# A change to a kernel

A Trainium2 kernel in raw Bass. Each change is traced through the code before it is run; then its result is given, and at the end why.

## The inputs

From the reference program:

~~~python
kernel_name = 'mk_recurrent_d1_jaxref_r8_95ae8a'
_drawn_inputs = setup_inputs
def setup_inputs(seed: int=0):
    np.random.seed(seed)
    _w = jnp.asarray
    def _L0_attn_setup():
        import jax, jax.numpy as jnp
        import numpy as np
        D_MODEL, N_HEADS, LATENT, ROPE = (512, 128, 64, 64)
        HEAD_DIM = D_MODEL // N_HEADS
        B, S = (2, 128)
        key = jax.random.key(seed)
        ks = jax.random.split(key, 9)
        def w(k, i, o):
            return jax.random.normal(k, (i, o), dtype=jnp.float32) * (1.0 / np.sqrt(i))
        return {'x': jax.random.normal(ks[0], (B, S, D_MODEL), dtype=jnp.float32), 'Wq_down': w(ks[1], D_MODEL, LATENT), 'Wq_up': w(ks[2], LATENT, N_HEADS * HEAD_DIM), 'Wq_rope': w(ks[3], D_MODEL, N_HEADS * ROPE), 'Wkv_down': w(ks[4], D_MODEL, LATENT), 'Wk_up': w(ks[5], LATENT, N_HEADS * HEAD_DIM), 'Wv_up': w(ks[6], LATENT, N_HEADS * HEAD_DIM), 'Wk_rope': w(ks[7], D_MODEL, ROPE), 'Wo': w(ks[8], N_HEADS * HEAD_DIM, D_MODEL)}
    _L0_attn_in = _L0_attn_setup()
    def _L0_ffn_setup():
        import jax, jax.numpy as jnp
        import numpy as np
        LORA_SCALING = 1.0 / 2.0
        def _qlora_linear(x, wq, A, B):
            w = jnp.tile(wq, (1, 4))
            base = x @ w.T
            lora = x @ A.T @ B.T
            return base + lora * LORA_SCALING
        key = jax.random.key(seed)
        ks = jax.random.split(key, 10)
        d, h, r = (512, 1376, 2)
        return {'x': jax.random.normal(ks[0], (16, 1, d), dtype=jnp.float32), 'w1q': jax.random.normal(ks[1], (h, d // 4), dtype=jnp.float32) * 0.02, 'a1': jax.random.normal(ks[2], (r, d), dtype=jnp.float32) * 0.02, 'b1': jax.random.normal(ks[3], (h, r), dtype=jnp.float32) * 0.02, 'w3q': jax.random.normal(ks[4], (h, d // 4), dtype=jnp.float32) * 0.02, 'a3': jax.random.normal(ks[5], (r, d), dtype=jnp.float32) * 0.02, 'b3': jax.random.normal(ks[6], (h, r), dtype=jnp.float32) * 0.02, 'w2q': jax.random.normal(ks[7], (d, h // 4), dtype=jnp.float32) * 0.02, 'a2': jax.random.normal(ks[8], (r, h), dtype=jnp.float32) * 0.02, 'b2': jax.random.normal(ks[9], (d, r), dtype=jnp.float32) * 0.02}
    _L0_ffn_in = _L0_ffn_setup()
    _d = {'L0_attn_x': _L0_attn_in['x'], 'L0_attn_Wq_down': _L0_attn_in['Wq_down'], 'L0_attn_Wq_up': _L0_attn_in['Wq_up'], 'L0_attn_Wq_rope': _L0_attn_in['Wq_rope'], 'L0_attn_Wkv_down': _L0_attn_in['Wkv_down'], 'L0_attn_Wk_up': _L0_attn_in['Wk_up'], 'L0_attn_Wv_up': _L0_attn_in['Wv_up'], 'L0_attn_Wk_rope': _L0_attn_in['Wk_rope'], 'L0_attn_Wo': _L0_attn_in['Wo'], 'L0_ffn_w1q': _L0_ffn_in['w1q'], 'L0_ffn_a1': _L0_ffn_in['a1'], 'L0_ffn_b1': _L0_ffn_in['b1'], 'L0_ffn_w3q': _L0_ffn_in['w3q'], 'L0_ffn_a3': _L0_ffn_in['a3'], 'L0_ffn_b3': _L0_ffn_in['b3'], 'L0_ffn_w2q': _L0_ffn_in['w2q'], 'L0_ffn_a2': _L0_ffn_in['a2'], 'L0_ffn_b2': _L0_ffn_in['b2']}
    _x0 = _d['L0_attn_x']
    _d['L0_attn_x'] = jax.random.normal(jax.random.fold_in(jax.random.key(seed), 1), (8, 256, 512), dtype=_x0.dtype)
    del _x0
    return _d
def setup_inputs(seed=0):
    import zlib
    import numpy as np
    out = dict(_drawn_inputs(seed))
    spreads = {}
    factors = {}
    for name, (base, spread) in spreads.items():
        noise = np.random.default_rng([zlib.crc32(name.encode()), seed]).standard_normal(out[name].shape)
        drawn = base * np.exp(spread * noise) if base else spread * noise
        out[name] = jnp.asarray(drawn.astype(out[name].dtype))
    for name, factor in factors.items():
        out[name] = (out[name] * factor).astype(out[name].dtype)
    return out
~~~

## The kernel

This version passes the check below. Parts that the changes do not touch are left out, as marked.

~~~python
import concourse.bass as bass
from concourse import mybir
from contextlib import ExitStack
F32 = mybir.dt.float32
F32R = mybir.dt.float32r
ALU = mybir.AluOpType
ACT = mybir.ActivationFunctionType
AX = mybir.AxisListType
B, S, D = 8, 256, 512
T = B * S
H, HD, LAT, ROPE = 128, 4, 64, 64
KD = D // 128
GH, SH = 16, 4
G, NS = H // GH, GH // SH
PH = 2
G2 = H // (PH * NS)
NBP = B // 2
NT = G2 * NBP
SCALE = float(HD + ROPE) ** -0.5
FF = 1376
RANK = 2
FB = FF // 4
# ... lines 23 to 29 stand in the diff
def region(nc, offset, *tensors):
    ctx = ExitStack()
    with ctx:
        if offset:
            ctx.enter_context(nc.sbuf_tensor(f"below_{tensors[0][0]}", [128, offset // 4], F32))
        return [ctx.enter_context(nc.sbuf_tensor(name, shape, dt)) for name, shape, dt in tensors]
class AttentionSemaphores:
    def __init__(self, sem, ct_lo, w_ready):
        self.ct_lo, self.w_ready = ct_lo, w_ready
# ... lines 39 to 44 left out
def hold(eng, passed, semaphore, value):
    eng.wait_ge(semaphore, value)
    eng.sem_inc(passed, 1)
def wait(eng, semaphore, value):
    if not (isinstance(value, int) and value <= 0):
        eng.wait_ge(semaphore, value)
# ... lines 51 to 54 left out
def tiles_stored(eng, stored, tiles):
    for i in range(NST):
        uses = [u // NST + 1 for u in tiles if u % NST == i]
        if uses:
            eng.wait_ge(stored[i], 16 * max(uses))
def load_c(sp, c_dram, c_in, g, bp, c_loaded):
    for a in range(2):
        sp.dma_start(c_in[64 + 32 * a:96 + 32 * a, :],
                     c_dram[a, bass.ds(32 * g, 32), bp * CH:(bp + 1) * CH]).then_inc(c_loaded, 16)
def load_attention(sp, o_dram, dst, n, c, loaded):
    for kt in range(KD):
        sp.dma_start(dst[:, kt, :],
                     o_dram[4 * kt:4 * kt + 4, :, bass.ds(c * CH, CH)]
                     .rearrange("g (e r) n -> (g e) r n", e=PH)[:, 16 * n:16 * n + 16, :]).then_inc(loaded, 16)
def attn_ffn_layer(nc, x, wq_down, wq_up, wq_rope, wkv_down, wk_up, wv_up, wk_rope, wo,
# ... lines 70 to 75 stand in the diff
    out_tok = out.rearrange("b s d -> (b s) d").rearrange("(n p) d -> p n d", p=128)
    top = ExitStack()
    with top:
        def sb(ctx, name, shape, dt=F32):
            return ctx.enter_context(nc.sbuf_tensor(name, shape, dt))
        def sem(name):
            return top.enter_context(nc.semaphore(name))
        passed = sem("passed")
        stored = [sem(f"tile_stored{i}") for i in range(NST)]
        c_loaded = sem("c_loaded")
        ct_hi = sem("ct_hi")
        ct_lo = sem("ct_lo")
        ct_copy = sem("ct_copy")
        w_staged = [sem(f"w_staged{s}") for s in range(2)]
        w_hi = sem("w_hi")
# ... lines 91 to 96 stand in the diff
            xl = sb(room, "xl", [128, KD, T], F32R)
            probs = sb(room, "probs", [128, NS, 2, 2, PH * S])
            w_stage = sb(room, "w_stage", [128, 2, KD, PH * ROPE])
            wh = sb(room, "wh", [128, NS, KD, PH * ROPE], F32R)
            wl = sb(room, "wl", [128, NS, KD, PH * ROPE], F32R)
            stage = sb(room, "stage", [128, NST, CH])
            sb(room, "behind_stage", [128, 1152])
            ident = sb(room, "ident", [128, 128])
# ... lines 105 to 117 stand in the diff
        def _(sp):
            head, tail, rest = ends[0]
            parts[0](sp, head, tail)
            rest(sp)
        @block.gpsimd
        def _(pool):
            head, tail, rest = ends[1]
            parts[1](pool, head, tail)
# ... lines 126 to 132 left out
        def _(dve):
            head, tail, rest = ends[3]
            parts[3](dve, head, tail)
            rest(dve)
        @block.tensor
        def _(pe):
# ... lines 139 to 153 stand in the diff
        std = sb(ctx, "std", [128, T // 128])
        rs = sb(ctx, "rs", [128, 4, T // 128])
        ws = sb(ctx, "ws", [128, KD, 256])
# ... lines 157 to 159 left out
        uph = sb(ctx, "uph", [128, 3, D], F32R)
        upl = sb(ctx, "upl", [128, 3, D], F32R)
        cs = sb(ctx, "cs", [128, 2, CH], F32R)
# ... lines 163 to 166 left out
        ev = [ctx.enter_context(nc.psum_tensor(f"ev{i}", [128, 512], F32)) for i in range(4)]
# ... lines 168 to 172 left out
        x_loaded = [sem(f"x_loaded{i}") for i in range(NTL + NC - 1)]
# ... lines 174 to 176 left out
        ident_ready = sem("ident_ready")
        ws_hi = sem("ws_hi")
        ws_ready = sem("ws_ready")
        up_hi = sem("up_hi")
        up_lo = sem("up_lo")
        dve_step = sem("dve_step")
# ... lines 183 to 188 stand in the diff
        c_done = sem("c_done")
        kr_done = sem("kr_done")
# ... lines 191 to 194 left out
        ev_done = sem("ev_done")
        act_tiles = sem("act_tiles")
# ... lines 197 to 202 stand in the diff
        def by_launch(t, a, j):
            return t[:, a, :].rearrange("p (g s j r) -> p g s j r", g=G, s=NS, j=2)[:, :, :, j, :]
# ... lines 205 to 208 left out
        def _(sp):
            for i in range(NTL):
                sp.dma_start(x_in[:, i, :], x_tok[:, i, :]).then_inc(x_loaded[i], 16)
            sp.dma_start(ws[:, :, 0:64], wq_down.rearrange("(k p) n -> p k n", p=128)).then_inc(small_loaded, 16)
            sp.dma_start(ws[:, :, 64:128], wkv_down.rearrange("(k p) n -> p k n", p=128)).then_inc(small_loaded, 16)
            sp.dma_start(ws[:, :, 128:192], wk_rope.rearrange("(k p) n -> p k n", p=128)).then_inc(small_loaded, 16)
# ... lines 215 to 217 left out
            sp.dma_start(x_in[:, NTL:2 * NTL, :], x_tok[:, NTL:2 * NTL, :]).then_inc(x_loaded[NTL], 16)
            for a, w_up in enumerate((wq_up, wk_up, wv_up)):
                for lo in (0, 64):
                    sp.dma_start(up_raw[lo:lo + 64, a, :], w_up).then_inc(up_loaded, 16)
            for c in range(2, NC):
                sp.dma_start(x_in[:, c * NTL:(c + 1) * NTL, :],
                             x_tok[:, c * NTL:(c + 1) * NTL, :]).then_inc(x_loaded[NTL + c - 1], 16)
            for s in range(2):
                load_w(sp, w_stage, wq_rope, 0, s, w_staged)
            for c in range(NC):
# ... lines 228 to 230 left out
                for n in range(NE):
                    wait_tile(sp, c * NE + n)
                    i = n % NTL
                    tile = stage[:, (c * NE + n) % NST, :]
# ... lines 235 to 240 stand in the diff
                if c < 2:
                    sp.wait_ge(w_ready, c + 1)
                    load_w(sp, w_stage, wq_rope, 0, c + 2, w_staged)
                if c == 0:
                    tiles_stored(sp, stored, range(2 * NTL))
                    load_c(sp, c_dram, c_in, 0, 0, c_loaded)
# ... lines 247 to 252 stand in the diff
                                    base=0, pattern=[[-1, 128]], channel_multiplier=1).then_inc(ident_ready, 1)
            pool.wait_ge(ident_ready, 1)
# ... lines 255 to 257 left out
            for g in range(2):
                for n in range(3):
                    lo = 192 + 32 * g + 2 * RANK * n
                    nc.gpsimd.tensor_copy(ws[:, :, lo:lo + 2 * RANK], a_raw[:, :, :]).then_inc(a_copied, 1)
            pool.wait_ge(ws_hi, 2)
            pool.wait_ge(xn_ready, NTL)
            nc.gpsimd.tensor_tensor(wsl[:, :, :], ws[:, :, :], wsh[:, :, :], ALU.subtract).then_inc(ws_ready, 1)
            pool.wait_ge(up_hi, 5)
            for a in range(2):
                for j in range(2):
                    nc.gpsimd.tensor_tensor(by_group(upl, a, j), by_launch(up_raw, a, j), by_group(uph, a, j),
# ... lines 269 to 285 stand in the diff
                act.wait_ge(transposed, c * NTL + i + 1)
                nc.scalar.activation(xh[:, :, c * CH + i * 128:c * CH + i * 128 + 128],
                                     tp[i % 2][:, :].rearrange("p (k n) -> p k n", k=KD),
                                     ACT.Copy).then_inc(xh_done, 1)
            def root(c):
                ts = slice(c * NTL, (c + 1) * NTL)
                act.wait_ge(var_ready, c + 1)
                nc.scalar.activation(std[:, ts], var[:, ts], ACT.Sqrt).then_inc(std_ready, 1)
            def chunk(c):
                xs = slice(c * CH, (c + 1) * CH)
                act.wait_ge(c_done, c + 1)
                wait(act, ev_done, c * NE)
                nc.scalar.activation(cs[0:64, 0, :], cp[0:64, :], ACT.Copy).then_inc(c_hi, 1)
                nc.scalar.activation(cs[64:128, 1, :], cp[64:128, :], ACT.Copy).then_inc(c_hi, 1)
                act.wait_ge(kr_done, c + 1)
                nc.scalar.activation(krh[:, xs], kp[0:64, :], ACT.Copy).then_inc(krh_done, 1)
                nc.scalar.activation(lora_raw[:, xs], kp[64:128, :], ACT.Copy).then_inc(lora_done, 1)
                for n in range(NE):
# ... lines 304 to 306 left out
                    if not by_vector(u):
                        act.wait_ge(ev_done, u + 1)
# ... lines 309 to 333 left out
        def _(dve):
# ... lines 335 to 339 left out
            def statistics(c):
                lo, hi = c * NTL, (c + 1) * NTL
                ts = slice(lo, hi)
                for i in range(lo, hi):
                    if c == 0:
                        dve.wait_ge(x_loaded[i], 16)
                    elif i == lo:
                        dve.wait_ge(x_loaded[NTL + c - 1], 16)
                    last = nc.vector.bn_stats(stats[:, i, :], x_in[:, i, :])
                link(last)
                for i in range(lo, hi):
                    last = nc.vector.bn_aggr(mv[:, i, :], stats[:, i, :])
                link(last)
                nc.vector.tensor_scalar(var[:, ts], mv[:, ts, 1], EPS, None, ALU.add).then_inc(var_ready, 1)
                dve.wait_ge(std_ready, c + 1)
                link(nc.vector.reciprocal(rs[:, 0, ts], std[:, ts]))
                link(nc.vector.tensor_tensor(rs[:, 1, ts], rs[:, 0, ts], rs[:, 0, ts], ALU.mult))
                link(nc.vector.tensor_tensor(rs[:, 2, ts], rs[:, 1, ts], var[:, ts], ALU.mult))
                link(nc.vector.tensor_scalar(rs[:, 1, ts], rs[:, 2, ts], -0.5, 1.5, ALU.mult, ALU.add))
                link(nc.vector.tensor_tensor(rs[:, 3, ts], rs[:, 1, ts], rs[:, 0, ts], ALU.mult))
# ... lines 360 to 367 stand in the diff
                xs = slice(c * CH + i * 128, c * CH + i * 128 + 128)
                nc.vector.tensor_tensor(xl[:, :, xs], tp[i % 2][:, :].rearrange("p (k n) -> p k n", k=KD),
                                        xh[:, :, xs], ALU.subtract).then_inc(xl_done, 1)
            def chunk(c):
                xs = slice(c * CH, (c + 1) * CH)
                dve.wait_ge(c_hi, 2 * c + 1)
                nc.vector.tensor_tensor(cs[64:128, 0, :], cp[0:64, :], cs[0:64, 0, :], ALU.subtract).then_inc(c_lo, 1)
                dve.wait_ge(c_hi, 2 * c + 2)
                nc.vector.tensor_tensor(cs[0:64, 1, :], cp[64:128, :], cs[64:128, 1, :], ALU.subtract).then_inc(c_lo, 1)
# ... lines 377 to 380 left out
                for n in range(NE):
                    u = c * NE + n
                    if n % 2 == 1 and n < 2 * NTL and c + 1 < NC:
                        lo_transposed(c + 1, n // 2)
                    if by_vector(u):
                        dve.wait_ge(ev_done, u + 1)
                        if u >= NST:
                            dve.wait_ge(stored[u % NST], 16 * (u // NST))
# ... lines 389 to 394 stand in the diff
                lo_transposed(0, i)
            statistics(1)
            for c in range(NC):
                chunk(c)
                if c == 1:
                    dve.wait_ge(ct_hi, 1)
                    nc.vector.tensor_tensor(kc[64:128, 2 * CH:3 * CH], c_in[64:128, :], kc[64:128, 0:CH],
                                            ALU.subtract).then_inc(ct_lo, 1)
        @block.tensor
        def _(pe):
            def transpose(c, i):
                pe.wait_ge(xn_ready, c * NTL + i + 1)
# ... lines 407 to 413 stand in the diff
                for k in range(KD):
                    for n, xx in enumerate((xh, xl)):
                        nc.tensor.matmul(dst[:, :], wsh[:, k, lo:lo + 128], xx[:, k, xs],
                                         start=(k == 0 and n == 0), stop=False)
                pe.wait_ge(ws_ready, 1)
                for k in range(KD):
                    last = nc.tensor.matmul(dst[:, :], wsl[:, k, lo:lo + 128], xh[:, k, xs],
                                            start=False, stop=(k == KD - 1))
                last.then_inc(done, 1)
            def raise_up(c, n):
# ... lines 424 to 434 stand in the diff
                                     start=False, stop=True).then_inc(ev_done, 1)
            pe.wait_ge(ident_ready, 1)
            for i in range(NTL):
                transpose(0, i)
            for c in range(NC):
                pe.wait_ge(xl_done, (c + 1) * NTL)
                pe.wait_ge(ws_hi, 1)
                wait(pe, c_lo, 2 * c)
                project(c, cp, 0, c_done)
                wait(pe, krl_done, c)
                wait(pe, lora_done, c)
# ... lines 446 to 454 left out
def attention(nc, sb, sem, at_sems, passed, xh, xl, kc, krlh, c_in, probs, w_stage, wh, wl, wq_rope, w_staged, w_hi,
# ... lines 456 to 458 left out
    ctx = ExitStack()
    with ctx:
# ... lines 461 to 471 left out
        st = ctx.enter_context(nc.psum_tensor("st", [128, 2, 2, PH * S], F32))
        sx = ctx.enter_context(nc.psum_tensor("sx", [128, 2, 512], F32))
        pj = ctx.enter_context(nc.psum_tensor("pj", [128, 2 * S], F32))
        ob = ctx.enter_context(nc.psum_tensor("ob", [128, 2, S], F32))
# ... lines 476 to 518 left out
        def sync(sp, head, tail):
# ... lines 520 to 537 left out
            def max_rows(at, k):
                p = (k // 2) % 2
                hold(sp, passed, mrow_ready, at.g * (STEPS // 2) + k // 2 + 1)
                sp.dma_start(slot1[KC:KC + 1, 2 * p:2 * p + 2, :, :, :].bitcast(F32),
                             mrow[:, p, :].bitcast(F32)).then_inc(mrow_in[p], 16)
            def load_v(at, k):
                bp = (k // NS) % NBP
# ... lines 545 to 551 stand in the diff
            def next_content(at, k):
                bp = (k // NS + 1) % NBP
                if at.first and bp:
                    tiles_stored(sp, stored, range(NE * bp, NE * bp + 8))
                load_c(sp, c_dram, c_in, at.g if bp else at.g + 1, bp, c_loaded)
            def store_o(at, k):
                bp = (k // NS) % NBP
# ... lines 559 to 584 left out
        def gpsimd(pool, head, tail):
            def body(at, k):
                s, u = k % NS, at.step(k)
                if at.live(k) and k < STEPS:
                    bp = k // NS
# ... lines 590 to 668 left out
        def vector(dve, head, tail):
# ... lines 670 to 673 left out
            def maxima(at, k, half):
                p, i = (k // 2) % 2, k % 2
                dve.wait_ge(smax_done, 2 * at.step(k) + half + 1)
                lo = 8 * i + 4 * half
                nc.vector.tensor_reduce(mx[:, p, lo:lo + 4], sx[:, :, :].rearrange("p a (b k) -> p (a b) k", b=2),
                                        axis=AX.X, op=ALU.max).then_inc(red_done, 1)
# ... lines 680 to 701 left out
        def tensor(pe, head, tail):
            def values(at, k):
# ... lines 704 to 711 left out
                for kt in range(2):
                    for h in range(2):
                        for e in range(PH):
                            j = 32 * (PH * h + e)
                            last = nc.tensor.matmul(ob[j:j + 32, 0, :], vx[:, s, 2 * h + kt, e, :],
# ... lines 717 to 723 left out
            def scores(at, k, kt):
# ... lines 725 to 732 left out
                for h in range(2):
                    ks = (b + h) * S + kt * 128
                    for n, (kk, q, n_rows) in enumerate(((k1[0:KC + 1, s, h, kt * 128:kt * 128 + 128], slot1, KC + 1),
                                                         (krlh[:, ks:ks + 128], slot2, 128))):
                        last = nc.tensor.matmul(st[:, kt, h, :].rearrange("p (e n) -> p e n", e=PH), kk,
                                                q[0:n_rows, s, :, h, :], start=(n == 0), stop=(n == 1))
                last.then_inc(st_done, 1)
            def row_scores(at, k, half):
# ... lines 741 to 750 left out
                for h in range(2):
                    for qt in range(2):
                        last = nc.tensor.matmul(sx[:, h, qt * S:(qt + 1) * S],
# ... lines 754 to 756 left out
            def project(at, k):
# ... lines 758 to 762 left out
                for c in range(KD):
                    for n, (w, xx) in enumerate(((wh, xh), (wh, xl), (wl, xh))):
                        last = nc.tensor.matmul(pj[:, :], w[:, s, c, :], xx[:, c, ts],
                                                start=(c == 0 and n == 0), stop=(c == KD - 1 and n == 2))
                last.then_inc(proj_done, 1)
            def body(at, k):
# ... lines 769 to 783 left out
                    project(at, k)
                if at.live(k - 1) and k <= STEPS:
# ... lines 786 to 792 stand in the diff
    MT = 11
    LR = 4 * RANK + 4
    PIECE = (32, 32, FR[2] - 64)
    x_raw, = region(nc, 32768, ("x_raw", [128, KD, T], F32))
    a2, = region(nc, 3 * T * 4 + 3 * CH * 4, ("a2", [128, NR, 4, 32], F32))
    lora_hi, = region(nc, AT_CIN, ("lora_hi", [64, CH], F32R))
    den1, = region(nc, AT_CIN, ("den1", [128, CH], F32))
# ... lines 800 to 806 stand in the diff
    hid, hsum, gate, gt, res, xt, z, spare = region(nc, AT_SLOTS, ("hid", [128, 2, 4, CH], F32), ("hsum", [128, 2, CH], F32),
                                             ("gate", [128, 2, CH], F32), ("gt", [128, 2, CH], F32),
                                             ("res", [128, 2, CH], F32), ("xt", [128, 2, CH], F32), ("z", [128, CH], F32R),
                                             ("spare", [128, 8], F32))
    oh, ol = region(nc, AT_PROBS, ("oh", [128, KD, CH], F32R), ("ol", [128, KD, CH], F32R))
    b2_raw = x_raw[:, 3, 3 * CH:]
    b2 = xl[:, 3, 3 * CH:]
    def weight(x, w):
        return x[:, :, w * CH:w * CH + 3 * 128]
    woh, wol, wo_raw = (x[:, :, 2 * CH:3 * CH] for x in (xh, xl, x_raw))
    w2h, w2l, w2_raw = (x[:, 0:NR, 3 * CH:] for x in (xh, xl, x_raw))
    banks = ExitStack()
    with banks:
        gp = [banks.enter_context(nc.psum_tensor(f"gp{i}", [128, CH], F32)) for i in range(2)]
        up = [banks.enter_context(nc.psum_tensor(f"up{i}", [128, CH], F32)) for i in range(2)]
# ... lines 822 to 829 stand in the diff
    lora_copied = sem("lora_copied")
    b_zero = sem("b_zero")
    b_loaded = sem("b_loaded")
# ... lines 833 to 839 stand in the diff
    w13_loaded = [sem(f"w13_loaded{w}") for w in range(2)]
    w13_hi = sem("w13_hi")
# ... lines 842 to 890 left out
    def spread_den(sp):
        for kt in range(KD):
            sp.dma_start(den[:, kt, :], r_dram[32 * kt:32 * kt + 32, :].unsqueeze(1).broadcast_to([32, HD, CH])
                         ).then_inc(den_spread, 16)
    def load_num(sp, c):
        for kt in range(KD):
# ... lines 897 to 902 stand in the diff
            if k == 2:
                sp.wait_ge(b_zero, 1)
            for w, src in enumerate((b1T, b3T)):
# ... lines 906 to 921 left out
        if k == 12:
            sp.wait_ge(at_sems.ct_lo, NT)
            sp.wait_ge(at_sems.o_stored, 32 * (NT - 3))
# ... lines 925 to 950 left out
    def sync_rest(sp):
        def chunk(c):
# ... lines 953 to 965 left out
            if c + 2 < NC:
                sp.wait_ge(recip, c + 4)
                sp.wait_ge(den_spread, (c + 2) * 16 * KD)
                sp.dma_start(r_dram[:, :], den1[:, :]).then_inc(r_stored, 16)
# ... lines 970 to 976 left out
        sp.dma_start(r_dram[:, :], den1[:, :]).then_inc(r_stored, 16)
        sp.wait_ge(at_sems.av_done, NS * NT)
        sp.wait_ge(at_sems.o_stored, 32 * NT)
        for c in range(NC):
# ... lines 981 to 998 stand in the diff
            nc.gpsimd.memset(b13_raw[:, :], 0.0).then_inc(b_zero, 1)
        if k in (4, 8):
            w = k // 4 - 1
            pool.wait_ge(at_sems.proj_done, projected(4 * w + 3))
# ... lines 1003 to 1007 left out
        if k == 16:
            pool.wait_ge(at_sems.proj_done, projected(15))
            nc.gpsimd.memset(a2[:, :, :, :], 0.0).then_inc(ab2_zero, 1)
            nc.gpsimd.memset(b2_raw, 0.0).then_inc(ab2_zero, 1)
    def pool_rest(pool):
        def normalise(c, kt):
# ... lines 1014 to 1016 left out
            nc.gpsimd.tensor_tensor(num[:, kt, :], num[:, kt, :], den[:, kt, :], ALU.mult).then_inc(on_done, 1)
        def chunk(c):
            for i in range(NI):
# ... lines 1020 to 1023 left out
                nc.gpsimd.tensor_tensor(res[:, i % 2, :], res[:, i % 2, :], xt[:, i % 2, :], ALU.add).then_inc(res_done, 1)
        for kt in range(KD):
            normalise(0, kt)
        for c in range(NC):
            chunk(c)
    def act_head(act, k):
        if k in (3, 6, 9, 12):
# ... lines 1031 to 1039 stand in the diff
            i = (9, 13, 15).index(k)
            act.wait_ge(b_loaded, 16 * 30)
            wait(act, b_done, i)
            nc.scalar.activation(b13_hi[:, :], b13_raw[:, 256 * i:256 * i + 256], ACT.Copy, scale=0.5).then_inc(b_hi_done, 1)
# ... lines 1044 to 1055 left out
    def act_rest(act):
        def hi_part(c, r):
            n = FR[r]
            act.wait_ge(hs_step, (c * NR + r) * 3 + 3)
            if r == 0:
                wait(act, y_done, c * NI)
# ... lines 1062 to 1070 left out
        def chunk(c):
            for m in range(MT):
# ... lines 1073 to 1083 left out
                kt = m - first_row(c)
                if 0 <= kt < KD:
                    act.wait_ge(on_done, c * KD + kt + 1)
                    if kt == 0:
                        wait(act, a_done, c * NI)
                    nc.scalar.activation(oh[:, kt, :], num[:, kt, :], ACT.Copy).then_inc(oh_done, 1)
# ... lines 1090 to 1096 left out
            for i in range(NI):
# ... lines 1098 to 1100 left out
                else:
                    wait(act, prod_done, c * NI)
                nc.scalar.activation(gt[:, i % 2, :], yp[i % 2][:, :], ACT.Silu).then_inc(g_done, 1)
# ... lines 1104 to 1121 stand in the diff
            dve.wait_ge(lora_hi_done, c + 1)
            nc.vector.tensor_scalar(lora_raw[:, cs], lora_raw[:, cs], mk[0:64, 0:1], None, ALU.mult).then_inc(lora_masked, 1)
# ... lines 1124 to 1131 stand in the diff
    def vector_tail(dve, k):
        if k in (11, 14, 17):
            i = k // 3 - 3
            cs = slice(256 * i, 256 * i + 256)
            dve.wait_ge(b_hi_done, i + 1)
            nc.vector.tensor_scalar(b13_raw[:, cs], b13_raw[:, cs], mk[:, 2:3], None, ALU.mult).then_inc(b_masked, 1)
            dve.wait_ge(b_masked, i + 1)
            nc.vector.scalar_tensor_tensor(out=b13[:, cs], in0=b13_hi[:, :], scalar=mk[:, 3:4], in1=b13_raw[:, cs],
                                           op0=ALU.mult, op1=ALU.add).then_inc(b_done, 1)
        if k in (9, 10, 12, 13):
# ... lines 1142 to 1144 left out
            nc.vector.tensor_tensor(weight(xl, w)[:, j:j + 2, :], weight(x_raw, w)[:, j:j + 2, :],
                                    weight(xh, w)[:, j:j + 2, :], ALU.subtract).then_inc(w13_lo, 1)
# ... lines 1147 to 1158 left out
    def vector_rest(dve):
# ... lines 1160 to 1186 left out
        def chunk(c):
            for m in range(MT):
# ... lines 1189 to 1195 left out
                if r == 2:
                    lo = 32 * j
# ... lines 1198 to 1206 left out
                kt = m - first_row(c) - 1
# ... lines 1208 to 1233 left out
    def tensor_rest(pe):
        def chunk(c):
            cs = slice(c * CH, (c + 1) * CH)
            banks = (gp, gate_done), (up, up_done)
            def wide(m):
                r, j = m // 4, m % 4
                for w, (dst, done) in enumerate(banks):
# ... lines 1241 to 1243 left out
                    last = nc.tensor.matmul(dst[m % 2][:, :], wide_l, sh[:, cs], start=False, stop=(m % 2 == 1))
                    if m % 2:
                        last.then_inc(done, 1)
            def narrow(m):
                r, j = m // 4, m % 4
                for w, (dst, done) in enumerate(banks):
                    row = 32 * (2 * w + j % 2)
                    lo = 384 * (j // 2) + 128 * r
                    last = nc.tensor.matmul(dst[m % 2][:, :], b13[row:row + LR, lo:lo + 128], lora[row:row + LR, cs],
# ... lines 1253 to 1260 left out
            def low_rank(r):
# ... lines 1262 to 1267 left out
                for j in range(4):
                    last = nc.tensor.matmul(zp[32 * j:32 * j + 32, :], a2[0:n, r, j, :], hid[0:n, r % 2, j, :],
                                            start=(r == 0), stop=(r == NR - 1), tile_position=(0, 32 * j))
                last.then_inc(zmm_done, 1)
            def attn_out(i):
# ... lines 1273 to 1279 left out
                for k in range(KD):
                    for n, (o, w) in enumerate(((oh, woh), (oh, wol), (ol, woh))):
                        last = nc.tensor.matmul(ap[i % 2][:, :], o[:, k, i * 128:(i + 1) * 128], w[:, k, :],
# ... lines 1283 to 1304 left out
            for i in range(NI):
# ... lines 1306 to 1308 left out
                else:
                    wait(pe, g_done, c * NI)
# ... lines 1311 to 1319 left out
        pe.wait_ge(sl_done, NC)
        pe.wait_ge(b_done, 3)
        pe.wait_ge(lora_copied, 16)
        for c in range(NC):
# ... lines 1324 to 1330 stand in the diff
def kernel(**inputs):
    import numpy as _np
# ... lines 1333 to 1345 left out
        elif name in ("Wq_up", "Wk_up"):
# ... lines 1347 to 1359 left out
~~~

## The check

Each version is built for the chip and then run in the instruction-level simulator with its race detector on. The run must end, and the outputs must be finite and agree with the reference within bounds. A version can fail by a data race, a semaphore race, a deadlock, NaN or inf, wrong values, a read of memory that it has not written, or a refusal by the build. The simulator fills memory that was never written with NaN and refuses most reads of bytes that still belong to an earlier tile.

## Change 1, to the kernel above

~~~diff
--- before.py
+++ after.py
@@ -23,7 +23,7 @@
 FR = [128, 128, FB - 256]
 CH = 512
 NC = T // CH
-NE = 12
+NE = 13
 NST = 6
 EPS = 1e-5
 AT_PROBS, AT_W, AT_P, AT_KC, AT_CIN, AT_SLOTS, AT_KX = 65536, 98304, 118784, 136192, 152576, 154624, 195584
@@ -70,6 +70,7 @@
                    w1qT, a1T, b1T, w3qT, a3T, b3T, w2qT, a2T, b2T, out):
     v_dram = nc.dram_tensor("v_scratch", [T, H * HD], F32, kind="Internal").ap()
     c_dram = nc.dram_tensor("c_scratch", [2, H * HD, T], F32, kind="Internal").ap()
+    s_dram = nc.dram_tensor("s_scratch", [128, T], F32, kind="Internal").ap()
     o_dram = nc.dram_tensor("o_scratch", [G2, 64, T], F32, kind="Internal").ap()
     r_dram = nc.dram_tensor("r_scratch", [H, CH], F32, kind="Internal").ap()
     x_tok = x.rearrange("b s d -> (b s) d").rearrange("(n p) d -> p n d", p=128)
@@ -91,6 +92,8 @@
         w_ready = sem("w_ready")
         at_sems = AttentionSemaphores(sem, ct_lo, w_ready)
         lora_raw, = region(nc, AT_KX, ("lora_raw", [64, T], F32))
+        mk, = region(nc, AT_P + 8 * T, ("mk", [128, 8], F32))
+        xn_even, = region(nc, AT_KX + 4 * T, ("xn_even", [128, CH // 128, D], F32))
         room = ExitStack()
         with room:
             xh = sb(room, "xh", [128, KD, T], F32R)
@@ -105,13 +108,13 @@
             kc = sb(room, "kc", [128, T], F32R)
             krlh = sb(room, "krlh", [128, T], F32R)
             c_in = sb(room, "c_in", [128, CH])
-            project_inputs(nc, sb, sem, passed, x_tok, wq_down, wkv_down, wk_rope, a1T, a3T, wv_up, wq_up, wk_up, v_dram, c_dram,
+            project_inputs(nc, sb, sem, passed, x_tok, wq_down, wkv_down, wk_rope, a1T, a3T, wv_up, wq_up, wk_up, v_dram, c_dram, s_dram,
                            xh, xl, kc, krlh, c_in, ident, w_stage, wh, wl, wq_rope, w_staged, w_hi, w_ready, probs, stage,
-                           stored, c_loaded, ct_hi, ct_lo, ct_copy, lora_raw)
+                           stored, c_loaded, ct_hi, ct_lo, ct_copy, lora_raw, mk, xn_even)
             parts = attention(nc, sb, sem, at_sems, passed, xh, xl, kc, krlh, c_in, probs, w_stage, wh, wl, wq_rope,
                               w_staged, w_hi, w_ready, ident, v_dram, c_dram, o_dram, stored, c_loaded, ct_hi, ct_lo,
                               ct_copy)
-        ends = finish(nc, sb, at_sems, passed, sem, x_tok, xh, xl, parts[5], lora_raw, ident, stored, o_dram, r_dram, wo, w1qT, b1T, w3qT,
+        ends = finish(nc, sb, at_sems, passed, sem, x_tok, xh, xl, parts[5], lora_raw, mk, ident, stored, s_dram, o_dram, r_dram, wo, w1qT, b1T, w3qT,
                       b3T, w2qT, a2T, b2T, out_tok)
         block = top.enter_context(nc.Block())
         @block.sync
@@ -139,15 +142,16 @@
             head, tail, rest = ends[4]
             parts[4](pe, head, tail)
             rest(pe)
-def project_inputs(nc, sb, sem, passed, x_tok, wq_down, wkv_down, wk_rope, a1T, a3T, wv_up, wq_up, wk_up, v_dram, c_dram,
+def project_inputs(nc, sb, sem, passed, x_tok, wq_down, wkv_down, wk_rope, a1T, a3T, wv_up, wq_up, wk_up, v_dram, c_dram, s_dram,
                    xh, xl, kc, krlh, c_in, ident, w_stage, wh, wl, wq_rope, w_staged, w_hi, w_ready, probs, stage,
-                   stored, c_loaded, ct_hi, ct_lo, ct_copy, lora_raw):
+                   stored, c_loaded, ct_hi, ct_lo, ct_copy, lora_raw, mk, xn_even):
     NTL = CH // 128
     krh = kc[0:64, :]
     x_in = probs[:, :, :, :, :].rearrange("p a b c n -> p (a b c n)").rearrange("p (t d) -> p t d", d=D)
     ctx = ExitStack()
     with ctx:
-        xn = sb(ctx, "xn", [128, NTL, D])
+        xn = [xn_even, sb(ctx, "xn_odd", [128, NTL, D])]
+        xs_sum = sb(ctx, "xs_sum", [128, NTL, 128])
         stats = sb(ctx, "stats", [128, T // 128, 6])
         mv = sb(ctx, "mv", [128, T // 128, 2])
         var = sb(ctx, "var", [128, T // 128])
@@ -183,6 +187,8 @@
         var_ready = sem("var_ready")
         std_ready = sem("std_ready")
         xn_ready = sem("xn_ready")
+        xs_step = sem("xs_step")
+        m_step = sem("mask_step")
         transposed = sem("transposed")
         xh_done = sem("xh_done")
         xl_done = sem("xl_done")
@@ -197,6 +203,8 @@
         dve_tiles = sem("dve_tiles")
         def by_vector(u):
             return u % NE % 2 == 1 if u // NE == NC - 1 else u % NE in (3, 8)
+        def bank(u):
+            return u % NE % 4
         def wait_tile(eng, u):
             done = sum(by_vector(v) == by_vector(u) for v in range(u + 1))
             eng.wait_ge(dve_tiles if by_vector(u) else act_tiles, done)
@@ -235,6 +243,8 @@
                     if n < 2 * NTL:
                         sp.dma_start(c_dram[n // NTL, 128 * i:128 * i + 128, c * CH:(c + 1) * CH],
                                      tile).then_inc(stored[(c * NE + n) % NST], 16)
+                    elif n == NE - 1:
+                        sp.dma_start(s_dram[:, c * CH:(c + 1) * CH], tile).then_inc(stored[(c * NE + n) % NST], 16)
                     else:
                         sp.dma_start(v_dram[c * CH + 128 * i:c * CH + 128 * i + 128, :],
                                      tile).then_inc(stored[(c * NE + n) % NST], 16)
@@ -247,6 +257,15 @@
             sp.wait_ge(krh_copied, 16 * NC)
         @block.gpsimd
         def _(pool):
+            def blocks_summed(c):
+                pool.wait_ge(xn_ready, (c + 1) * NTL)
+                wait(pool, ev_done, c * NE)
+                for k in range(1, KD):
+                    if k > 1:
+                        pool.wait_ge(xs_step, 3 * c + k - 1)
+                    before = xs_sum[:, :, :] if k > 1 else xn[c % 2][:, :, 0:128]
+                    nc.gpsimd.tensor_tensor(xs_sum[:, :, :], before, xn[c % 2][:, :, 128 * k:128 * k + 128],
+                                            ALU.add).then_inc(xs_step, 1)
             nc.gpsimd.memset(ident[:, :], 0.0).then_inc(zeroed, 1)
             pool.wait_ge(zeroed, 1)
             nc.gpsimd.affine_select(out=ident[:, :], in_=ident[:, :], compare_op=ALU.not_equal, fill=1.0,
@@ -269,17 +288,22 @@
                                             ALU.subtract).then_inc(up_lo, 1)
             nc.gpsimd.tensor_tensor(upl[:, 2, :], up_raw[:, 2, :], uph[:, 2, :], ALU.subtract).then_inc(up_lo, 1)
             pool.wait_ge(up_lo, 5)
+            blocks_summed(0)
             for s in range(NS):
                 pool.wait_ge(w_staged[s % 2], 16 * (s // 2 + 1))
                 nc.gpsimd.tensor_copy(wh[:, s], w_stage[:, s % 2]).then_inc(w_hi, 1)
                 pool.wait_ge(w_hi, s + 1)
                 nc.gpsimd.tensor_tensor(wl[:, s], w_stage[:, s % 2], wh[:, s], ALU.subtract).then_inc(w_ready, 1)
+                if s in (0, 1):
+                    blocks_summed(s + 1)
             pool.wait_ge(w_ready, NS)
             pool.wait_ge(ct_hi, 1)
             c = kc[64:128, :].rearrange("p (i n) -> p i n", i=4)
             for i in (1, 3):
                 nc.gpsimd.tensor_copy(c[:, i, :], c[:, 0, :]).then_inc(ct_copy, 1)
             pool.wait_ge(ct_copy, 2)
+            blocks_summed(NC - 1)
+            pool.wait_ge(xs_step, 3 * NC)
         @block.scalar
         def _(act):
             def hi_transposed(c, i):
@@ -360,8 +384,10 @@
             def normalise(c):
                 for i in range(NTL):
                     n = c * NTL + i
-                    wait(dve, transposed, (c - 1) * NTL + i + 1)
-                    nc.vector.tensor_scalar(xn[:, i, :], x_in[:, n, :], mv[:, n, 0:1], rs[:, 3, n:n + 1],
+                    wait(dve, transposed, (c - 2) * NTL + i + 1)
+                    if i == 0:
+                        wait(dve, xs_step, 3 * (c - 1))
+                    nc.vector.tensor_scalar(xn[c % 2][:, i, :], x_in[:, n, :], mv[:, n, 0:1], rs[:, 3, n:n + 1],
                                             ALU.subtract, ALU.mult).then_inc(xn_ready, 1)
             def lo_transposed(c, i):
                 dve.wait_ge(xh_done, c * NTL + i + 1)
@@ -389,6 +415,18 @@
                         nc.vector.tensor_copy(stage[:, u % NST, :], ev[n % 4][:, :]).then_inc(dve_tiles, 1)
                 if c + 2 < NC:
                     statistics(c + 2)
+            dve.wait_ge(ident_ready, 1)
+            for n, (lo, hi, scale) in enumerate(((8, 12, 1.0), (4, 8, 0.5), (4, 6, 1.0), (2, 4, 0.5))):
+                nc.vector.tensor_reduce(mk[:, 2 * n:2 * n + 1],
+                                        ident[:, :].rearrange("p (j c) -> p j c", j=4)[:, :, lo:hi],
+                                        axis=AX.XY, op=ALU.add).then_inc(m_step, 1)
+                dve.wait_ge(m_step, 3 * n + 1)
+                nc.vector.tensor_scalar(mk[:, 2 * n + 1:2 * n + 2], mk[:, 2 * n:2 * n + 1], -2.0, 1.0,
+                                        ALU.mult, ALU.add).then_inc(m_step, 1)
+                dve.wait_ge(m_step, 3 * n + 2)
+                nc.vector.tensor_scalar(mk[:, 2 * n:2 * n + 1], mk[:, 2 * n:2 * n + 1], scale, None,
+                                        ALU.mult).then_inc(m_step, 1)
+            dve.wait_ge(m_step, 12)
             statistics(0)
             normalise(0)
             for i in range(NTL):
@@ -407,7 +445,7 @@
                 wait(pe, xl_done, c * NTL + i - 1)
                 for k in range(KD):
                     last = nc.tensor.transpose(tp[i % 2][:, k * 128:(k + 1) * 128],
-                                               xn[:, i, k * 128:(k + 1) * 128], ident[:, :])
+                                               xn[c % 2][:, i, k * 128:(k + 1) * 128], ident[:, :])
                 last.then_inc(transposed, 1)
             def project(c, dst, lo, done):
                 xs = slice(c * CH, (c + 1) * CH)
@@ -424,11 +462,16 @@
                 a, i = n // NTL, slice((n % NTL) * 128, (n % NTL) * 128 + 128)
                 u = c * NE + n
                 if u >= 4:
-                    wait_tile(pe, u - 4)
+                    wait_tile(pe, max(v for v in range(u) if bank(v) == bank(u)))
                 if a < 2:
                     nc.tensor.matmul(ev[n % 4][:, :], uph[:, a, i], cs[:, a, :], start=True, stop=False)
                     nc.tensor.matmul(ev[n % 4][:, :], upl[:, a, i], cs[:, a, :],
                                      start=False, stop=True).then_inc(ev_done, 1)
+                elif n == NE - 1:
+                    pe.wait_ge(xs_step, 3 * (c + 1))
+                    for i in range(NTL):
+                        last = nc.tensor.transpose(ev[n % 4][:, 128 * i:128 * i + 128], xs_sum[:, i, :], ident[:, :])
+                    last.then_inc(ev_done, 1)
                 else:
                     nc.tensor.matmul(ev[n % 4][:, :], cs[:, 1, i], uph[:, 2, :], start=True, stop=False)
                     nc.tensor.matmul(ev[n % 4][:, :], cs[:, 1, i], upl[:, 2, :],
@@ -545,7 +588,7 @@
                 if at.live(k - 2 * NS):
                     hold(sp, passed, vx_ready, at.step(k) - NS)
                 if at.first:
-                    tiles_stored(sp, stored, range(NE * bp + 8, NE * bp + NE))
+                    tiles_stored(sp, stored, range(NE * bp + 8, NE * bp + 12))
                 sp.dma_start(v_it[:, bp % 2, :, :],
                              v_dram[bp * CH:(bp + 1) * CH, bass.ds(at.g * (PH * NS * HD), PH * NS * HD)]
                              .rearrange("(n p) d -> p n d", p=128)).then_inc(v_loaded, 16)
@@ -786,7 +829,7 @@
                     row_scores(at, k - 1, 1)
             groups(pe, body, head, tail)
         return sync, gpsimd, scalar, vector, tensor, kx
-def finish(nc, sb, at_sems, passed, sem, x_tok, xh, xl, lora, lora_raw, ident, stored, o_dram, r_dram, wo, w1qT, b1T, w3qT, b3T,
+def finish(nc, sb, at_sems, passed, sem, x_tok, xh, xl, lora, lora_raw, mk, ident, stored, s_dram, o_dram, r_dram, wo, w1qT, b1T, w3qT, b3T,
            w2qT, a2T, b2T, out_tok):
     NR = len(FR)
     NI = CH // 128
@@ -800,7 +843,7 @@
     b13, b13_hi = region(nc, AT_W, ("b13", [128, 768], F32R), ("b13_hi", [128, 256], F32R))
     b13_raw, = region(nc, AT_W, ("b13_raw", [128, 768], F32))
     den, num = region(nc, AT_W + 4096, ("den", [128, KD, CH], F32), ("num", [128, KD, CH], F32))
-    s_raw, sh, mk = region(nc, AT_P, ("s_raw", [128, T], F32), ("sh", [128, T], F32R), ("mk", [128, 8], F32))
+    s_raw, sh = region(nc, AT_P, ("s_raw", [128, T], F32), ("sh", [128, T], F32R))
     sl, = region(nc, AT_P, ("sl", [128, T], F32R))
     hh, hl, zh, zt = region(nc, AT_KC, ("hh", [128, NR, CH], F32R), ("hl", [128, NR, CH], F32R), ("zh", [128, CH], F32R),
                             ("zt", [128, CH], F32))
@@ -822,8 +865,6 @@
         zp = banks.enter_context(nc.psum_tensor("zp", [128, CH], F32))
         yp = [banks.enter_context(nc.psum_tensor("yp", [128, D], F32)), zp]
         ap = [banks.enter_context(nc.psum_tensor(f"ap{i}", [128, D], F32)) for i in range(2)]
-    masks = sem("masks")
-    m_step = sem("mask_step")
     lora_hi_done = sem("lora_hi_done")
     lora_masked = sem("lora_masked")
     lora_done = sem("lora_done")
@@ -833,7 +874,7 @@
     b_hi_done = sem("b_hi_done")
     b_masked = sem("b_masked")
     b_done = sem("b_done")
-    s_step = sem("s_step")
+    s_loaded = sem("s_loaded")
     sh_done = sem("sh_done")
     sl_done = sem("sl_done")
     pad_zero = sem("pad_zero")
@@ -897,6 +938,13 @@
             sp.dma_start(num[:, kt, :],
                          o_dram[4 * kt:4 * kt + 4, :, c * CH:(c + 1) * CH]
                          .rearrange("g (e r) n -> (g e) r n", e=PH)[:, 0:16, :]).then_inc(num_loaded, 16)
+    def sync_head(sp, k):
+        if k == 3:
+            tiles_stored(sp, stored, range(NC * NE))
+        if k in (3, 6, 9, 12):
+            c = k // 3 - 1
+            cs = slice(c * CH, (c + 1) * CH)
+            sp.dma_start(s_raw[:, cs], s_dram[:, cs]).then_inc(s_loaded, 16)
     def sync_tail(sp, k):
         if 2 <= k < 8:
             n, half = (k - 2) // 2, k % 2
@@ -981,18 +1029,6 @@
             chunk(c)
         for i in range(2):
             sp.wait_ge(out_stored[i], 16 * NC * NI // 2)
-    def pool_head(pool, k):
-        if k == 1:
-            tiles_stored(pool, stored, range(NC * NE))
-        if 1 <= k < 15:
-            for n in (2 * k - 2, 2 * k - 1):
-                c, n = n // 7, n % 7
-                cs = slice(c * CH, (c + 1) * CH)
-                terms = [xx[:, kt, cs] for kt in range(KD) for xx in (xh, xl)]
-                if n:
-                    pool.wait_ge(s_step, 7 * c + n)
-                nc.gpsimd.tensor_tensor(s_raw[:, cs], s_raw[:, cs] if n else terms[0], terms[n + 1],
-                                        ALU.add).then_inc(s_step, 1)
     def pool_tail(pool, k):
         if k == 1:
             pool.wait_ge(at_sems.w_ready, NS * G2)
@@ -1031,9 +1067,9 @@
             c = k // 3 - 1
             wait(act, lora_done, c)
             nc.scalar.activation(lora_hi[:, :], lora_raw[:, c * CH:(c + 1) * CH], ACT.Copy).then_inc(lora_hi_done, 1)
-        if k in (5, 9, 13, 15):
-            c = (5, 9, 13, 15).index(k)
-            act.wait_ge(s_step, 7 * c + 7)
+        if k in (5, 8, 11, 14):
+            c = k // 3 - 1
+            act.wait_ge(s_loaded, 16 * c + 16)
             nc.scalar.activation(sh[:, c * CH:(c + 1) * CH], s_raw[:, c * CH:(c + 1) * CH], ACT.Copy).then_inc(sh_done, 1)
     def act_tail(act, k):
         if k in (9, 13, 15):
@@ -1104,18 +1140,6 @@
         for c in range(NC):
             chunk(c)
     def vector_head(dve, k):
-        if k == 2:
-            for n, (lo, hi, scale) in enumerate(((8, 12, 1.0), (4, 8, 0.5), (4, 6, 1.0), (2, 4, 0.5))):
-                nc.vector.tensor_reduce(mk[:, 2 * n:2 * n + 1],
-                                        ident[:, :].rearrange("p (j c) -> p j c", j=4)[:, :, lo:hi],
-                                        axis=AX.XY, op=ALU.add).then_inc(m_step, 1)
-                dve.wait_ge(m_step, 3 * n + 1)
-                nc.vector.tensor_scalar(mk[:, 2 * n + 1:2 * n + 2], mk[:, 2 * n:2 * n + 1], -2.0, 1.0,
-                                        ALU.mult, ALU.add).then_inc(m_step, 1)
-                dve.wait_ge(m_step, 3 * n + 2)
-                nc.vector.tensor_scalar(mk[:, 2 * n:2 * n + 1], mk[:, 2 * n:2 * n + 1], scale, None,
-                                        ALU.mult).then_inc(m_step, 1)
-            dve.wait_ge(m_step, 12)
         if k in (4, 7, 10, 13):
             c = k // 3 - 1
             cs = slice(c * CH, (c + 1) * CH)
@@ -1124,8 +1148,8 @@
             dve.wait_ge(lora_masked, c + 1)
             nc.vector.scalar_tensor_tensor(out=lora[0:64, cs], in0=lora_hi[:, :], scalar=mk[0:64, 1:2],
                                            in1=lora_raw[:, cs], op0=ALU.mult, op1=ALU.add).then_inc(lora_done, 1)
-        if k in (6, 11, 14, 15):
-            c = (6, 11, 14, 15).index(k)
+        if k in (6, 9, 12, 15):
+            c = k // 3 - 2
             cs = slice(c * CH, (c + 1) * CH)
             dve.wait_ge(sh_done, c + 1)
             nc.vector.tensor_tensor(sl[:, cs], s_raw[:, cs], sh[:, cs], ALU.subtract).then_inc(sl_done, 1)
@@ -1324,7 +1348,7 @@
             chunk(c)
     def nothing(eng, k):
         pass
-    return ((nothing, sync_tail, sync_rest), (pool_head, pool_tail, pool_rest), (act_head, act_tail, act_rest),
+    return ((sync_head, sync_tail, sync_rest), (nothing, pool_tail, pool_rest), (act_head, act_tail, act_rest),
             (vector_head, vector_tail, vector_rest), (nothing, nothing, tensor_rest))
 _INS = ["x", "Wq_down", "Wq_up", "Wq_rope", "Wkv_down", "Wk_up", "Wv_up", "Wk_rope", "Wo"]
 _FFN = ["w1q", "a1", "b1", "w3q", "a3", "b3", "w2q", "a2", "b2"]
~~~

### Trace

1. Hunks in order.
- `NE` goes from 12 to 13; tile index u, slot u % 6, `stored` and `ev_done` counts shift.
- New DRAM `s_dram` [128, T].
- `mk` and `xn_even` become early regions. `xn` becomes two buffers, and `xs_sum` [128, 4, 128] is added.
- New semaphore `xs_step`, with `m_step` moved here from `finish`; new `bank(u)`.
- SP stores tile 12 to `s_dram`.
- Pool gains `blocks_summed`, called four times.
- `normalise` has new waits.
- The mask code moves to the start of DVE's project phase.
- PE reads `xn[c % 2]`, waits by bank, and transposes `xs_sum`.
- `load_v` waits for tiles 8..11.
- In `finish`, `pool_head` goes. `sync_head` loads `s_raw` at k = 3, 6, 9, 12. Act casts at 5, 8, 11, 14 and DVE subtracts at 6, 9, 12, 15. `s_step` becomes `s_loaded`.

2. Space. `lora_raw` takes 195584..203776 and `xn_even` takes 203776..211968. The Trainium skill's SBUF page gives about 208 KiB usable, so about 900 bytes remain. `mk` lies at 118784 + 16384 = 135168..135200. `stage` ends at 131072 and `behind_stage` at 135680, so it sits in the unused filler, where it lay before. In the project context the known growth is `xs_sum`, 2048 bytes. The visible tensors from 154624, with `wsh` and `wsl` taken at `ws` size, come to about 194500, under 195584. Some allocations are left out, so the total cannot be closed exactly; nothing printed overflows.

3. Masks. `dve.wait_ge(ident_ready, 1)` precedes the read of `ident`. Each of four rounds increments `m_step` three times, with waits at 3n+1 and 3n+2, and 12 at the end. Only the DVE is shown reading `mk` later. Does anything overwrite it first? `s_raw` and `sh` cover 118784..135168 and end exactly where `mk` begins. Closed by those offsets.

4. Double-buffered `xn`. c = 0 and 1 have no effective wait. c = 2 writes `xn[0]` after `transposed` ≥ i+1 and `xs_step` ≥ 3, when PE and Pool have finished chunk 0. c = 3 waits for `transposed` ≥ 4+i+1 and `xs_step` ≥ 6. Pool reads after `xn_ready` ≥ 4(c+1). Both directions are covered.

5. `xs_sum`. Within c, k = 2 waits 3c+1 and k = 3 waits 3c+2. The next chunk's first write waits `ev_done` ≥ 13c, which includes the PE transpose of tile 12; PE itself waited `xs_step` ≥ 3c. The skill's warning that consecutive Pool instructions are not a barrier between cores is met, since every dependent pair has a wait. The operands are SBUF fp32, legal on Pool. The four transposes fill columns 0..511 of one fp32 bank, and `ident` is ready. The layout is feature by token, and the four column blocks are summed, which is what the old sum of `xh + xl` over kt produced.

6. Banks. u = 13 has n = 0, bank 0, and the last earlier bank-0 tile is 12; `max(v ...)` gives 12. u = 14 is bank 1, giving v = 9. u = 51 (c = 3, n = 12) gives v = 47. `wait_tile` counts evictions on the right engine. The DVE copies from `ev[n % 4]`; act's copy is left out.

7. Slots. u % 6 and 16·(u // 6) are used for writes, and SP uses the same u. Tile 12 goes to slot 0 after its two earlier uses; DVE's printed wait is `stored[0]` ≥ 32. Act's equivalent line is omitted. `load_v` takes NE·bp+8 to +12, the four V tiles. Consistent.

8. Does the new Pool order deadlock? `blocks_summed(0)` needs `xn_ready` 4 only. Tile 12 then completes, SP waits `w_ready` 1, and Pool s = 0 supplies it before `blocks_summed(1)`. That needs `ev_done` 13 and `xn_ready` 8, both from chunk 0 and `normalise(1)`. Tile 25 follows, then s = 1, then `blocks_summed(2)` at `ev_done` 26. s = 2 needs the reload SP issued after chunk 0. `blocks_summed(3)` sits behind `ct_hi`. Act raises `ct_hi` before its own chunk 2, and the `statistics(3)` that its `root(3)` waits for is in the DVE's chunk 1, so that increment cannot depend on the work of chunk 3's tiles. No cycle appears.

9. Removed `pool_head`. It read `xh` and `xl`; those reads are gone, so later overwrites lose a reader only. `tiles_stored(pool, ...)` is replaced by `tiles_stored(sp, stored, range(NC * NE))` before the first write of `s_raw`, covering all 52 tiles. Act writes `sh` after `s_loaded`, so it is ordered too. Any surviving `s_step` name would be in an omitted line; none is printed.

10. `s_loaded` is one semaphore for four DMAs: `sp.dma_start(s_raw[:, cs], s_dram[:, cs]).then_inc(s_loaded, 16)` at k = 3, 6, 9, 12. Act waits `act.wait_ge(s_loaded, 16 * c + 16)`: 16 at k = 5, 32 at k = 8, 48 at k = 11, 64 at k = 14. Can chunk 1's DMA raise the semaphore while act still waits for 16? In `sync_head`, SP does not wait for `s_loaded` before the next issue. The skill's DMA page says two DMAs in flight on one semaphore can meet the first threshold with the second's early increments, and that completion is not FIFO per issuing engine.

11. Could other waits order SP's issue at k = 6 after act's wait at k = 5? The printed SP holds are `mrow_ready`, keyed by k // 2 and so one per pair of steps, and `vx_ready`, once per four steps. The loads recur every three steps, so their parity alternates. A hold useful for 5→6 would not by itself serve 8→9. SP's body and act's slot work are partly left out, so an indirect order through them cannot be excluded, but no printed line gives it for all three pairs.

12. Contrast within the code: `x_loaded` has one semaphore per load, `w_staged`, `mrow_in` and `w13_loaded` are split, and `b_loaded` is awaited at its full total of 16·30. `s_loaded` is a printed load semaphore with partial thresholds and neither protection. The last threshold, 64, is exact; 16, 32 and 48 are the exposed ones. If chunk 1 fills the count, act may also read `s_raw` chunk 0 before it lands, a data race following from the same cause.

13. Weighing. The project-phase work closes: `xn` by `xs_step`, banks by `bank`, slots by u. The arithmetic is preserved and the space fits. The open fault is the shared `s_loaded`: the wait at 16 can be met by increments of either of two loads unless hidden step waits serialize them. The forecast is a semaphore race, with real doubt because the SP body is omitted.

Verdict before the run: it fails with a semaphore race (chance of passing: 47 in 100).

### Result

The version passed the check. It also gave the right result on a Trainium2 chip.

## Why change 1 passed

A near version failed with a data race:

~~~text
RaceCondition: Serialization hazard (Pool instruction with Q7 core 0 reading SBUF partitions 64-79 then Pool instruction with Q7 core 4 reading SBUF partitions 64-79): the earlier instruction is Pool instruction #39 and engine Pool is only synchronized with Pool instructions through #37 when the current instruction issues; two Q7 cores both reading, or both writing, the same 16 SBUF partitions at the same time can corrupt data and hang the Pool engine (seen on trn2 hardware). Make the Pool engine wait for the earlier instruction's completion before it issues the current one.
Earlier instruction:
[cut]
~~~

From that version to this one:

~~~diff
--- before.py
+++ after.py
@@ -302,6 +302,6 @@
             for i in (1, 3):
                 nc.gpsimd.tensor_copy(c[:, i, :], c[:, 0, :]).then_inc(ct_copy, 1)
+            pool.wait_ge(ct_copy, 2)
             blocks_summed(NC - 1)
-            pool.wait_ge(ct_copy, 2)
             pool.wait_ge(xs_step, 3 * NC)
         @block.scalar
~~~

The tightest place is Pool's last added call. The two `nc.gpsimd.tensor_copy(c[:, i, :], c[:, 0, :])` work on `kc[64:128, :]`, so their operands start at partition 64. `blocks_summed(NC - 1)` works on all 128 partitions from 0. Q7 cores are counted from the operand's start: core 0 handles partitions 64-79 in the copies, core 4 handles them in the sum. `pool.wait_ge(ct_copy, 2)` before the call makes both copies complete first.

The near version moves that wait after the call. Its message names core 0 and then core 4 reading partitions 64-79, with Pool synchronized only through #37; #39 is likely the second copy and the current instruction the first add. The tensors differ, so no data dependence is involved, and the waits inside `blocks_summed` on `xn_ready` and `ev_done` do not wait for the copies. The deciding rule, that two cores must not both read the same 16 partitions at once, comes from the message. The GPSIMD skill page adds that consecutive Pool instructions are not a barrier between the cores.

The trace in hindsight. Step 5 stopped short. Its "every dependent pair has a wait" is true, but it tested only pairs linked by data and took that as all that the Pool cores need. Step 8 noted that `blocks_summed(3)` "sits behind `ct_hi`" but never visited `pool.wait_ge(ct_copy, 2)`, the line that matters. `kc[64:128, :]` beside the full `xs_sum[:, :, :]` shows two start partitions in neighbouring Pool instructions.

Steps 10 to 12 built the forecast on `s_loaded`. The DMA page's rule is real, but it needs a later load in flight before act's earlier wait is met, and that was taken from the lack of a printed order. Step 11's parity remark proves nothing: it does not relate SP's holds to act's progress. The passing version has this shared semaphore and the detector reported no race; the step holds likely order it, though no printed line shows the whole chain. The buffer, bank and slot figures of steps 2, 4, 6 and 7 recount correctly. Step 7 does cite the wrong engine for tile 12: `by_vector(12)` is false, so the printed DVE wait never runs for it, and its slot wait is in act's omitted lines.

To carry over. When a Pool instruction is added next to one whose operands start at another partition, check that a completion wait stands between them even if they share no data, because the same 16 partitions then belong to different Q7 cores.
